# LSTM over 512 steps added to its input, split-fp16 matmuls

A Trainium2 kernel in raw Bass, and a series of changes to it. Each change is traced through the code, then its result is given.

The kernel runs a 512-step LSTM over a batch of 32 and adds each hidden state to x, with 512 hidden units laid out as four blocks of 32 rows on the 128 partitions. The sync engine loads x, eight steps at a time, into a four-slot ring, stores the results from the same slots, and moves each staged input projection into `xw`. The vector engine splits x and h into high and low fp16 parts, takes the low part of the weights, transposes x and h, and updates the cell; the tensor engine multiplies them into two gate banks and two projection banks. The scalar engine scales and rounds the weights, seeds each gate bank with its projection and computes the gate functions. Counted semaphores order every handover: transfers add 16, and compute instructions add 1.

## The reference

~~~python
import numpy as np
import jax
import jax.numpy as jnp
def _softmax(x, axis=-1):
    return jax.nn.softmax(x, axis=axis)
def _gelu(x):
    return jax.nn.gelu(x, approximate=True)
def _silu(x):
    return jax.nn.silu(x)
def _sigmoid(x):
    return jax.nn.sigmoid(x)
def _layernorm(x, axis=-1, eps=1e-05):
    m = jnp.mean(x, axis=axis, keepdims=True)
    v = jnp.var(x, axis=axis, keepdims=True)
    return (x - m) / jnp.sqrt(v + eps)
def _scatter_add(tgt, idx, src, axis=0):
    return tgt.at[idx].add(src)
def _segment_sum(src, seg, n):
    return jax.ops.segment_sum(src, seg, n)
kernel_name = 'mk_cond_resid_d1_seqx_r2_45fdf4'
def setup_inputs(seed: int=0):
    np.random.seed(seed)
    _w = jnp.asarray
    def _rec_inputs():
        import jax
        import jax.numpy as jnp
        _rk = jax.random.key(seed)
        x = -0.000125 + 0.9999 * jax.random.normal(jax.random.fold_in(_rk, 1), (32, 512, 512), jnp.float32)
        _lenS = 512 - jax.random.randint(jax.random.fold_in(_rk, 7), (32,), 0, max(1, 512 // 4) + 1, jnp.int32)
        _lenS2 = 512 - jax.random.randint(jax.random.fold_in(_rk, 8), (32,), 0, max(1, 512 // 4) + 1, jnp.int32)
        cond_1024 = -0.00493535 + 1.00056 * jax.random.normal(jax.random.fold_in(_rk, 11), (32, 512), jnp.float32)
        return (x, cond_1024)
    x, cond_1024 = _rec_inputs()
    def _L0_cond_setup():
        import jax, jax.numpy as jnp
        import numpy as np
        import math
        N, T, D, H = (64, 256, 512, 512)
        key = jax.random.key(seed)
        k1, k2, k3, k4 = jax.random.split(key, 4)
        x = jax.random.normal(k1, (N, T, D), dtype=jnp.float32)
        h0 = jax.random.normal(k2, (N, H), dtype=jnp.float32)
        Wx = jax.random.normal(k3, (D, 4 * H), dtype=jnp.float32) / math.sqrt(D)
        Wh = jax.random.normal(k4, (H, 4 * H), dtype=jnp.float32) / math.sqrt(H)
        b = jnp.zeros((4 * H,), dtype=jnp.float32)
        return {'x': x, 'h0': h0, 'Wx': Wx, 'Wh': Wh, 'b': b}
    _L0_cond_all = _L0_cond_setup()
    _L0_cond_in = {k: v for k, v in _L0_cond_all.items() if k in ('Wx', 'Wh', 'b')}
    del _L0_cond_all
    return {'x': x, 'cond_1024': cond_1024, 'L0_cond_Wx': _L0_cond_in['Wx'], 'L0_cond_Wh': _L0_cond_in['Wh'], 'L0_cond_b': _L0_cond_in['b']}
def reference(x, cond_1024, L0_cond_Wx, L0_cond_Wh, L0_cond_b):
    import jax
    import jax.numpy as jnp
    def _L0_cond_ref(x, h0, Wx, Wh, b):
        import jax, jax.numpy as jnp
        import numpy as np
        import math
        N, T, D, H = (64, 256, 512, 512)
        Hdim = h0.shape[1]
        c0 = jnp.zeros_like(h0)
        xW = jnp.einsum('ntd,dk->tnk', x, Wx) + b
        def step(carry, xw_t):
            prev_h, prev_c = carry
            a = xw_t + prev_h @ Wh
            i = jax.nn.sigmoid(a[:, :Hdim])
            f = jax.nn.sigmoid(a[:, Hdim:2 * Hdim])
            o = jax.nn.sigmoid(a[:, 2 * Hdim:3 * Hdim])
            g = jnp.tanh(a[:, 3 * Hdim:])
            next_c = f * prev_c + i * g
            next_h = o * jnp.tanh(next_c)
            return ((next_h, next_c), next_h)
        _, hs = jax.lax.scan(step, (h0, c0), xW)
        return jnp.transpose(hs, (1, 0, 2))
    x = x + _L0_cond_ref(x, cond_1024, L0_cond_Wx, L0_cond_Wh, L0_cond_b)
    return x
_drawn_inputs = setup_inputs
def setup_inputs(seed=0):
    import zlib
    import numpy as np
    out = dict(_drawn_inputs(seed))
    spreads = {'L0_cond_b': (0.0, 0.1)}
    factors = {}
    for name, (base, spread) in spreads.items():
        noise = np.random.default_rng([zlib.crc32(name.encode()), seed]).standard_normal(out[name].shape)
        drawn = base * np.exp(spread * noise) if base else spread * noise
        out[name] = jnp.asarray(drawn.astype(out[name].dtype))
    for name, factor in factors.items():
        out[name] = (out[name] * factor).astype(out[name].dtype)
    return out
~~~

## The kernel

This version passes the check below.

~~~python
from contextlib import ExitStack
import concourse.bass as bass
from concourse import mybir
ALU = mybir.AluOpType
ACT = mybir.ActivationFunctionType
F32 = mybir.dt.float32
F16 = mybir.dt.float16
P = 128
GATES = 4
WSCALE = 64.0
BODY = 8
SLOTS = 4
ITEM_AHEAD = 6
XT_AHEAD = 10
def lstm_residual(nc, x, h0, w_x, w_h, bias, out):
    N, T, D = x.shape
    H = h0.shape[1]
    J = D // P
    assert D == H and J * N == P and w_x.shape[1] == GATES * H
    G = GATES * P
    GROUP = P // N
    assert GROUP == J and BODY == 2 * GROUP
    RING = BODY * SLOTS
    CHUNKS = T // BODY
    TAIL = 2 * BODY
    assert T % BODY == 0 and T >= 2 * RING and XT_AHEAD < TAIL
    X_DMA = 16 * J
    MOVE_DMA = 16
    UNSCALE = 1.0 / WSCALE
    x_v = [x[:, :, j * P:(j + 1) * P] for j in range(J)]
    out_v = [out[:, :, j * P:(j + 1) * P] for j in range(J)]
    w_v = [w.rearrange("(j k e) g -> k j e g", j=J, k=J)[k] for w in (w_x, w_h) for k in range(J)]
    with ExitStack() as ctx:
        def sb(name, shape, dt):
            return ctx.enter_context(nc.sbuf_tensor(name, shape, dt))
        def psum(name, shape, dt):
            return ctx.enter_context(nc.psum_tensor(name, shape, dt))
        def sem(name):
            return ctx.enter_context(nc.semaphore(name))
        w_hi = sb("w_hi", [P, 2, J, J, G], F16)
        w_lo = sb("w_lo", [P, 2, J, J, G], F16)
        w_raw = sb("w_raw", [P, 2 * J, GATES * H], F32)
        bias_raw = sb("bias_raw", [P, J, G], F32)
        bias_sc = sb("bias_sc", [P, J, G], F32)
        x_ring = sb("x_ring", [P, RING * P], F32)
        h0_raw = sb("h0_raw", [P, P], F32)
        x_parts = sb("x_parts", [P, 2, P], F16)
        xT = sb("xT", [P, 2, 2, J, N, GROUP], F16)
        xw_stage = sb("xw_stage", [P, 2, G], F32)
        xw = sb("xw", [P, 2, GROUP, G], F32)
        h_hi = sb("h_hi", [P, P], F16)
        h_lo = sb("h_lo", [P, P], F16)
        h_full = sb("h_full", [P, P], F32)
        hT_hi = sb("hT_hi", [P, P], F16)
        hT_lo = sb("hT_lo", [P, P], F16)
        i_f = sb("i_f", [P, 2 * P], F32)
        g_gate = sb("g_gate", [P, P], F32)
        o_gate = sb("o_gate", [P, P], F32)
        c_state = sb("c_state", [P, P], F32)
        i_g = sb("i_g", [P, P], F32)
        f_c = sb("f_c", [P, P], F32)
        tanh_c = sb("tanh_c", [P, P], F32)
        gates = [psum(f"gates{p}", [P, G], F32) for p in range(2)]
        xw_ps = [psum(f"xw_ps{p}", [P, G], F32) for p in range(2)]
        w_loaded = [sem(f"w_loaded{n}") for n in range(2 * J)]
        bias_loaded = sem("bias_loaded")
        h0_loaded = sem("h0_loaded")
        w_hi_ready = sem("w_hi_ready")
        w_lo_ready = sem("w_lo_ready")
        bias_ready = sem("bias_ready")
        banks_open = sem("banks_open")
        c_zeroed = sem("c_zeroed")
        x_loaded = sem("x_loaded")
        out_stored = sem("out_stored")
        x_hi_ready = sem("x_hi_ready")
        x_lo_ready = sem("x_lo_ready")
        xT_ready = sem("xT_ready")
        xw_in_psum = sem("xw_in_psum")
        xw_staged = sem("xw_staged")
        xw_moved = [sem(f"xw_moved{p}") for p in range(2)]
        seeded = sem("seeded")
        gates_ready = sem("gates_ready")
        if_ready = sem("if_ready")
        g_ready = sem("g_ready")
        o_ready = sem("o_ready")
        i_g_ready = sem("i_g_ready")
        c_ready = sem("c_ready")
        tanh_c_ready = sem("tanh_c_ready")
        h_hi_ready = sem("h_hi_ready")
        h_full_ready = sem("h_full_ready")
        h_lo_ready = sem("h_lo_ready")
        hT_hi_ready = sem("hT_hi_ready")
        hT_lo_ready = sem("hT_lo_ready")
        out_ready = sem("out_ready")
        block = ctx.enter_context(nc.Block())
        def steps(engine, step):
            with nc.Fori(0, T - TAIL, BODY, engines=(engine,), hint_back_edge=True) as t0:
                for s in range(BODY):
                    step(t0 + s, s, TAIL)
            for t in range(T - TAIL, T):
                step(t, t % BODY, T - 1 - t)
        @block.sync
        def _(sp):
            def in_ring(j, slot):
                rows = x_ring[j * N:(j + 1) * N, bass.ds(slot * (BODY * P), BODY * P)]
                return rows.rearrange("n (t f) -> n t f", f=P)
            def load(slot, t0):
                for j in range(J):
                    sp.dma_start(in_ring(j, slot), x_v[j][:, bass.ds(t0, BODY), :]).then_inc(x_loaded, 16)
            def store(slot, t0):
                for j in range(J):
                    sp.dma_start(out_v[j][:, bass.ds(t0, BODY), :], in_ring(j, slot)).then_inc(out_stored, 16)
            def move(m, m8):
                j, group = m8 % GROUP, m8 // GROUP
                sp.wait_ge(xw_staged, m + 1)
                sp.dma_start(xw[j * N:(j + 1) * N, group, :, :], xw_stage[:, m8 % 2, :]
                             ).then_inc(xw_moved[m8 % 2], MOVE_DMA)
            def chunk(c, first=False, moves=BODY, loads=True):
                slot = (c + (SLOTS - 1)) % SLOTS
                t_in, t_out = (c + (SLOTS - 1)) * BODY, (c - 1) * BODY
                if not isinstance(c, int):
                    slot, t_in, t_out = sp.snap(slot), sp.snap(t_in), sp.snap(t_out)
                for s in range(BODY):
                    if s < moves:
                        move(c * BODY + s + ITEM_AHEAD, (s + ITEM_AHEAD) % BODY)
                    if s == 3 and not first:
                        sp.wait_ge(out_ready, c * BODY)
                        store(slot, t_out)
                    if s == BODY - 1 and loads:
                        if not first:
                            sp.wait_ge(out_stored, c * X_DMA)
                        load(slot, t_in)
            load(0, 0)
            for n in range(J):
                sp.dma_start(w_raw[:, n, :], w_v[n]).then_inc(w_loaded[n], 16)
            for j in range(J):
                src = bias.rearrange("(o g f) -> o g f", o=1, g=GATES)[:, :, j * P:(j + 1) * P]
                sp.dma_start(bias_raw[:, j, :].rearrange("p (g f) -> p g f", g=GATES),
                             src.broadcast_to([P, GATES, P])).then_inc(bias_loaded, 16)
            for n in range(J, 2 * J):
                sp.dma_start(w_raw[:, n, :], w_v[n]).then_inc(w_loaded[n], 16)
            sp.wait_ge(x_loaded, X_DMA)
            load(1, BODY)
            sp.wait_ge(x_loaded, 2 * X_DMA)
            load(2, 2 * BODY)
            for m in range(ITEM_AHEAD):
                move(m, m)
            chunk(0, first=True)
            with sp.Fori(1, CHUNKS - (SLOTS - 1)) as c:
                chunk(c)
            for c in range(CHUNKS - (SLOTS - 1), CHUNKS - 1):
                chunk(c, loads=False)
            chunk(CHUNKS - 1, moves=BODY - ITEM_AHEAD, loads=False)
            sp.wait_ge(out_ready, T)
            store((CHUNKS - 1) % SLOTS, T - BODY)
            sp.wait_ge(out_stored, CHUNKS * X_DMA)
        @block.tensor
        def _(pe):
            def recur(parity, k, stationary, w, last=False):
                for j in range(J):
                    mm = nc.tensor.matmul(gates[parity][j * N:(j + 1) * N, :], stationary[:, k * N:(k + 1) * N],
                                          w[:, 1, k, j, :], start=False, stop=last, skip_group_check=True)
                return mm
            def project(m8):
                j, group = m8 % GROUP, m8 // GROUP
                products = [(k, 0, w_hi) for k in range(J)] + [(k, 0, w_lo) for k in range(J)] \
                    + [(k, 1, w_hi) for k in range(J)]
                for n, (k, part, w) in enumerate(products):
                    mm = nc.tensor.matmul(xw_ps[m8 % 2][:, :],
                                          xT[:, group, part, k, :, :].rearrange("f n r -> f (n r)"),
                                          w[:, 0, k, j, :], start=(n == 0), stop=(n == len(products) - 1))
                return mm
            def step(t, s, left):
                now = t + 1 if isinstance(t, int) else pe.snap(t + 1)
                pe.wait_ge(seeded, now)
                pe.wait_ge(hT_hi_ready, now)
                for k in range(J):
                    recur(s % 2, k, hT_hi, w_hi)
                for k in range(J):
                    recur(s % 2, k, hT_hi, w_lo)
                pe.wait_ge(hT_lo_ready, now)
                for k in range(J):
                    mm = recur(s % 2, k, hT_lo, w_hi, last=(k == J - 1))
                mm.then_inc(gates_ready, 1)
                if left >= ITEM_AHEAD:
                    m8 = (s + ITEM_AHEAD) % BODY
                    if m8 % GROUP == 0:
                        pe.wait_ge(xT_ready, t + (ITEM_AHEAD + GROUP))
                    project(m8).then_inc(xw_in_psum, 1)
            pe.wait_ge(w_hi_ready, 1)
            for p in range(2):
                mm = nc.tensor.matmul(gates[p][:, :], w_hi[:, 0, 0, 0, 0:P], w_hi[:, 0, 0, 0, :],
                                      start=True, stop=True)
            mm.then_inc(banks_open, 1)
            pe.wait_ge(w_lo_ready, J)
            for m in range(ITEM_AHEAD):
                if m % GROUP == 0:
                    pe.wait_ge(xT_ready, m + GROUP)
                if m >= 2:
                    pe.wait_ge(xw_staged, m - 1)
                project(m).then_inc(xw_in_psum, 1)
            pe.wait_ge(w_lo_ready, 2 * J)
            pe.wait_ge(xw_staged, ITEM_AHEAD)
            steps(mybir.EngineType.PE, step)
        @block.scalar
        def _(act):
            def seed(t, s):
                if s % GROUP == 0:
                    for p in range(2):
                        act.wait_ge(xw_moved[p], (t + GROUP) * (MOVE_DMA // 2))
                nc.scalar.activation(gates[s % 2][:, :], xw[:, s // GROUP, s % GROUP, :],
                                     ACT.Copy).then_inc(seeded, 1)
            def step(t, s, left):
                act.wait_ge(gates_ready, t + 1)
                bank = gates[s % 2]
                nc.scalar.activation(i_f[:, :], bank[:, 0:2 * P], ACT.Sigmoid,
                                     scale=UNSCALE).then_inc(if_ready, 1)
                nc.scalar.activation(g_gate[:, :], bank[:, 3 * P:4 * P], ACT.Tanh,
                                     scale=UNSCALE).then_inc(g_ready, 1)
                nc.scalar.activation(o_gate[:, :], bank[:, 2 * P:3 * P], ACT.Sigmoid,
                                     scale=UNSCALE).then_inc(o_ready, 1)
                act.wait_ge(c_ready, t + 1)
                nc.scalar.activation(tanh_c[:, :], c_state[:, :], ACT.Tanh).then_inc(tanh_c_ready, 1)
                if left >= 2:
                    act.wait_ge(o_ready, t + 1)
                    seed(t + 2, (s + 2) % BODY)
            def split_hi(n):
                act.wait_ge(w_loaded[n], 16)
                src = w_raw[:, n, :].rearrange("p (g j f) -> p j g f", g=GATES, j=J)
                dst = w_hi[:, n // J, n % J, :, :].rearrange("p j (g f) -> p j g f", g=GATES)
                for j in range(J):
                    a = nc.scalar.activation(dst[:, j, :, :], src[:, j, :, :], ACT.Copy, scale=WSCALE)
                a.then_inc(w_hi_ready, 1)
            act.dma_start(h0_raw[:, :], h0.rearrange("n (j f) -> j n f", j=J)).then_inc(h0_loaded, 16)
            act.preload_act_table_set("sigmoid_and_others")
            for n in range(J):
                split_hi(n)
            act.wait_ge(bias_loaded, 16 * J)
            nc.scalar.activation(bias_sc[:, :, :], bias_raw[:, :, :], ACT.Copy, scale=WSCALE).then_inc(bias_ready, 1)
            for n in range(J, 2 * J):
                split_hi(n)
            act.wait_ge(banks_open, 1)
            seed(0, 0)
            seed(1, 1)
            steps(mybir.EngineType.Activation, step)
        @block.vector
        def _(dve):
            def in_ring(t):
                return x_ring[:, bass.ds((t % RING) * P, P)]
            def prepare_x(t, s):
                count = t + 1 if isinstance(t, int) else dve.snap(t + 1)
                nc.vector.tensor_copy(x_parts[:, 0, :], in_ring(t)).then_inc(x_hi_ready, 1)
                dve.wait_ge(x_hi_ready, count)
                nc.vector.tensor_tensor(x_parts[:, 1, :], in_ring(t), x_parts[:, 0, :],
                                        ALU.subtract).then_inc(x_lo_ready, 1)
                dve.wait_ge(x_lo_ready, count)
                nc.vector.transpose(xT[:, s // GROUP, :, :, :, s % GROUP],
                                    x_parts[:, :, :].rearrange("p a (k n) -> p a k n", k=J)).then_inc(xT_ready, 1)
            def stage(m, m8):
                dve.wait_ge(xw_in_psum, m + 1)
                if not isinstance(m, int) or m >= 2:
                    dve.wait_ge(xw_moved[m8 % 2], (m - m8 % 2) * (MOVE_DMA // 2))
                nc.vector.tensor_tensor(xw_stage[:, m8 % 2, :], xw_ps[m8 % 2][:, :], bias_sc[:, m8 % GROUP, :],
                                        ALU.add).then_inc(xw_staged, 1)
            def transpose_h(ready, part, to, done, count):
                dve.wait_ge(ready, count)
                nc.vector.transpose(to[:, :], part[:, :]).then_inc(done, 1)
            def step(t, s, left):
                now = t + 1 if isinstance(t, int) else dve.snap(t + 1)
                dve.wait_ge(if_ready, now)
                nc.vector.tensor_tensor(f_c[:, :], i_f[:, P:2 * P], c_state[:, :], ALU.mult)
                dve.wait_ge(g_ready, now)
                nc.vector.tensor_tensor(i_g[:, :], i_f[:, 0:P], g_gate[:, :], ALU.mult).then_inc(i_g_ready, 1)
                dve.wait_ge(i_g_ready, now)
                nc.vector.tensor_tensor(c_state[:, :], i_g[:, :], f_c[:, :], ALU.add).then_inc(c_ready, 1)
                dve.wait_ge(tanh_c_ready, now)
                if left:
                    nc.vector.tensor_tensor(h_hi[:, :], o_gate[:, :], tanh_c[:, :],
                                            ALU.mult).then_inc(h_hi_ready, 1)
                    transpose_h(h_hi_ready, h_hi, hT_hi, hT_hi_ready, t + 2)
                nc.vector.tensor_tensor(h_full[:, :], o_gate[:, :], tanh_c[:, :],
                                        ALU.mult).then_inc(h_full_ready, 1)
                dve.wait_ge(h_full_ready, now)
                if left:
                    nc.vector.tensor_tensor(h_lo[:, :], h_full[:, :], h_hi[:, :],
                                            ALU.subtract).then_inc(h_lo_ready, 1)
                    transpose_h(h_lo_ready, h_lo, hT_lo, hT_lo_ready, t + 2)
                if left >= ITEM_AHEAD:
                    stage(t + ITEM_AHEAD, (s + ITEM_AHEAD) % BODY)
                if left >= XT_AHEAD:
                    if (s + XT_AHEAD) % BODY == 0:
                        dve.wait_ge(x_loaded, (t + (XT_AHEAD + BODY)) * (X_DMA // BODY))
                    prepare_x(t + XT_AHEAD, (s + XT_AHEAD) % BODY)
                nc.vector.tensor_tensor(in_ring(t), in_ring(t), h_full[:, :], ALU.add).then_inc(out_ready, 1)
            def split_lo(n):
                dve.wait_ge(w_hi_ready, n + 1)
                src = w_raw[:, n, :].rearrange("p (g j f) -> p j g f", g=GATES, j=J)
                hi = w_hi[:, n // J, n % J, :, :].rearrange("p j (g f) -> p j g f", g=GATES)
                lo = w_lo[:, n // J, n % J, :, :].rearrange("p j (g f) -> p j g f", g=GATES)
                for j in range(J):
                    v = nc.vector.scalar_tensor_tensor(out=lo[:, j, :, :], in0=src[:, j, :, :], scalar=WSCALE,
                                                       in1=hi[:, j, :, :], op0=ALU.mult, op1=ALU.subtract)
                v.then_inc(w_lo_ready, 1)
            nc.vector.memset(c_state[:, :], 0.0).then_inc(c_zeroed, 1)
            dve.wait_ge(h0_loaded, 16)
            nc.vector.tensor_copy(h_hi[:, :], h0_raw[:, :]).then_inc(h_hi_ready, 1)
            transpose_h(h_hi_ready, h_hi, hT_hi, hT_hi_ready, 1)
            nc.vector.tensor_tensor(h_lo[:, :], h0_raw[:, :], h_hi[:, :], ALU.subtract).then_inc(h_lo_ready, 1)
            transpose_h(h_lo_ready, h_lo, hT_lo, hT_lo_ready, 1)
            dve.wait_ge(x_loaded, X_DMA)
            for t in range(2 * GROUP):
                if t:
                    dve.wait_ge(xT_ready, t)
                prepare_x(t, t)
                if t >= GROUP:
                    split_lo(t - GROUP)
            dve.wait_ge(bias_ready, 1)
            for m in range(GROUP):
                stage(m, m)
                split_lo(J + m)
            dve.wait_ge(x_loaded, 2 * X_DMA)
            for t in range(BODY, XT_AHEAD):
                dve.wait_ge(xT_ready, t)
                prepare_x(t, t % BODY)
            for m in range(GROUP, ITEM_AHEAD):
                stage(m, m)
            dve.wait_ge(c_zeroed, 1)
            steps(mybir.EngineType.DVE, step)
_INS = ['x', 'cond_1024', 'L0_cond_Wx', 'L0_cond_Wh', 'L0_cond_b']
def kernel(**inputs):
    import numpy as _np
    import concourse.bacc as _bacc
    from concourse import mybir as _mybir
    from concourse.bass_utils import run_bass_kernel_spmd as _run
    nc = _bacc.Bacc("TRN2", target_bir_lowering=False, num_devices=1)
    arrays, args = {}, []
    for name in _INS:
        a = _np.ascontiguousarray(inputs[name])
        arrays[f"in_{name}_dram"] = a
        args.append(nc.dram_tensor(f"in_{name}_dram", a.shape, _mybir.dt.from_np(a.dtype), kind="ExternalInput").ap())
    o = nc.dram_tensor("out_0_dram", inputs['x'].shape, _mybir.dt.float32, kind="ExternalOutput").ap()
    lstm_residual(nc, *args, o)
    r = _run(nc, [arrays], core_ids=[0])
    return r.results[0]["out_0_dram"]
~~~

## The check

Each version is built for the chip and then run in the instruction-level simulator with its race detector on. The run must end, and the outputs must be finite and agree with the reference within bounds. A version can fail by a data race (a PSUM bank conflict among them), a semaphore race, a deadlock, NaN or inf, wrong values, a read of memory that it has not written, or a refusal by the build. The simulator fills memory that was never written with NaN and refuses most reads of bytes that still belong to an earlier tile.

## Change 1, to the kernel above

~~~diff
--- before.py
+++ after.py
@@ -133,14 +133,10 @@
             load(0, 0)
             for n in range(J):
                 sp.dma_start(w_raw[:, n, :], w_v[n]).then_inc(w_loaded[n], 16)
-            for j in range(J):
-                src = bias.rearrange("(o g f) -> o g f", o=1, g=GATES)[:, :, j * P:(j + 1) * P]
-                sp.dma_start(bias_raw[:, j, :].rearrange("p (g f) -> p g f", g=GATES),
-                             src.broadcast_to([P, GATES, P])).then_inc(bias_loaded, 16)
+            sp.wait_ge(x_loaded, X_DMA)
+            load(1, BODY)
             for n in range(J, 2 * J):
                 sp.dma_start(w_raw[:, n, :], w_v[n]).then_inc(w_loaded[n], 16)
-            sp.wait_ge(x_loaded, X_DMA)
-            load(1, BODY)
             sp.wait_ge(x_loaded, 2 * X_DMA)
             load(2, 2 * BODY)
             for m in range(ITEM_AHEAD):
@@ -231,7 +227,12 @@
                 for j in range(J):
                     a = nc.scalar.activation(dst[:, j, :, :], src[:, j, :, :], ACT.Copy, scale=WSCALE)
                 a.then_inc(w_hi_ready, 1)
-            act.dma_start(h0_raw[:, :], h0.rearrange("n (j f) -> j n f", j=J)).then_inc(h0_loaded, 16)
+            for j in range(J):
+                act.dma_start(h0_raw[j * N:(j + 1) * N, :], h0[:, j * P:(j + 1) * P]).then_inc(h0_loaded, 16)
+            for j in range(J):
+                src = bias.rearrange("(o g f) -> o g f", o=1, g=GATES)[:, :, j * P:(j + 1) * P]
+                act.dma_start(bias_raw[:, j, :].rearrange("p (g f) -> p g f", g=GATES),
+                              src.broadcast_to([P, GATES, P])).then_inc(bias_loaded, 16)
             act.preload_act_table_set("sigmoid_and_others")
             for n in range(J):
                 split_hi(n)
@@ -302,7 +303,7 @@
                                                        in1=hi[:, j, :, :], op0=ALU.mult, op1=ALU.subtract)
                 v.then_inc(w_lo_ready, 1)
             nc.vector.memset(c_state[:, :], 0.0).then_inc(c_zeroed, 1)
-            dve.wait_ge(h0_loaded, 16)
+            dve.wait_ge(h0_loaded, 16 * J)
             nc.vector.tensor_copy(h_hi[:, :], h0_raw[:, :]).then_inc(h_hi_ready, 1)
             transpose_h(h_hi_ready, h_hi, hT_hi, hT_hi_ready, 1)
             nc.vector.tensor_tensor(h_lo[:, :], h0_raw[:, :], h_hi[:, :], ALU.subtract).then_inc(h_lo_ready, 1)
~~~

The change issues the bias loads from the scalar queue, splits the `h0_raw` load into `J` transfers with a matching wait, and puts `load(1, BODY)` ahead of the second half of the weights. Two things are to be checked: whether `h0_loaded` at `16 * J` means every row of `h0_raw` has landed, and whether the moved wait on `x_loaded` still separates the first two x loads.

The scalar queue issues `J` = 4 transfers into `h0_raw[j * N:(j + 1) * N, :]`, rows 0-31, 32-63, 64-95 and 96-127, each adding 16 to `h0_loaded`. They total 64, and the vector engine waits for `16 * J` = 64. The Trainium skill, "DMA: Bandwidth & Descriptors", says that only a transfer's full 16 means its data has landed; 64 needs the full 16 of all four, so every row is in place before `tensor_copy` reads it. Each block receives `h0[:, j * P:(j + 1) * P]`, the layout that the rearranged single load gave. The four bias transfers likewise bring `bias_loaded` to 64, and all are issued before the scalar engine waits for it.

`load(0, 0)` adds 4 * 16 = 64 to `x_loaded`. `load(1, BODY)` follows `sp.wait_ge(x_loaded, X_DMA)`, and `load(2, 2 * BODY)` follows the wait for 128, so a count of 64 can only come from the first load. The weights with n = 4 to 7 now follow a wait that transfers alone satisfy, and each still has its own `w_loaded[n]`.

Verdict: it passes the check.

Result: the version passed the check.

## Change 2, to the kernel above

~~~diff
--- before.py
+++ after.py
@@ -133,10 +133,6 @@
             load(0, 0)
             for n in range(J):
                 sp.dma_start(w_raw[:, n, :], w_v[n]).then_inc(w_loaded[n], 16)
-            for j in range(J):
-                src = bias.rearrange("(o g f) -> o g f", o=1, g=GATES)[:, :, j * P:(j + 1) * P]
-                sp.dma_start(bias_raw[:, j, :].rearrange("p (g f) -> p g f", g=GATES),
-                             src.broadcast_to([P, GATES, P])).then_inc(bias_loaded, 16)
             for n in range(J, 2 * J):
                 sp.dma_start(w_raw[:, n, :], w_v[n]).then_inc(w_loaded[n], 16)
             sp.wait_ge(x_loaded, X_DMA)
@@ -224,6 +220,11 @@
                 if left >= 2:
                     act.wait_ge(o_ready, t + 1)
                     seed(t + 2, (s + 2) % BODY)
+            def load_bias():
+                for j in range(J):
+                    src = bias.rearrange("(o g f) -> o g f", o=1, g=GATES)[:, :, j * P:(j + 1) * P]
+                    act.dma_start(bias_raw[:, j, :].rearrange("p (g f) -> p g f", g=GATES),
+                                  src.broadcast_to([P, GATES, P])).then_inc(bias_loaded, 16)
             def split_hi(n):
                 act.wait_ge(w_loaded[n], 16)
                 src = w_raw[:, n, :].rearrange("p (g j f) -> p j g f", g=GATES, j=J)
@@ -235,6 +236,8 @@
             act.preload_act_table_set("sigmoid_and_others")
             for n in range(J):
                 split_hi(n)
+                if n == 0:
+                    load_bias()
             act.wait_ge(bias_loaded, 16 * J)
             nc.scalar.activation(bias_sc[:, :, :], bias_raw[:, :, :], ACT.Copy, scale=WSCALE).then_inc(bias_ready, 1)
             for n in range(J, 2 * J):
~~~

The change moves the bias loads from the sync queue into a scalar-queue function, `load_bias`, called after `split_hi(0)`. Two things are to be checked: whether `bias_loaded` reaches `16 * J` from transfers issued before the scalar engine waits on it, and whether the `w_loaded` semaphores that `split_hi` waits on still rise without depending on the scalar engine's progress.

`load_bias` issues `J` = 4 transfers, one into each `bias_raw[:, j, :]`, and each adds 16 to `bias_loaded`, 64 in all. It is called once, at `n == 0`, between `split_hi(0)` and `split_hi(1)`. `act.wait_ge(bias_loaded, 16 * J)` comes after the loop in the same instruction stream, so the four transfers have been issued before the engine waits on them. The sync queue's bias loads are deleted, so 64 needs the full 16 of each of these four, and the activation into `bias_sc` reads a filled `bias_raw`.

The sync engine issues `load(0, 0)`, the weights with n = 0 to 3 and the weights with n = 4 to 7 with no wait among them. Its first wait is `sp.wait_ge(x_loaded, X_DMA)`, which the 4 * 16 = 64 of `load(0, 0)` meet. Each `w_loaded[n]` gets 16 from one transfer, none of which needs the scalar engine. `split_hi(0)` therefore passes, `load_bias` is reached, the remaining splits pass, and `bias_ready` rises to 1 for the vector engine.

Verdict: it passes the check.

Result: the version passed the check.

## Change 3, on top of change 1

~~~diff
--- before.py
+++ after.py
@@ -133,10 +133,14 @@
             load(0, 0)
             for n in range(J):
                 sp.dma_start(w_raw[:, n, :], w_v[n]).then_inc(w_loaded[n], 16)
+            for j in range(J):
+                src = bias.rearrange("(o g f) -> o g f", o=1, g=GATES)[:, :, j * P:(j + 1) * P]
+                sp.dma_start(bias_raw[:, j, :].rearrange("p (g f) -> p g f", g=GATES),
+                             src.broadcast_to([P, GATES, P])).then_inc(bias_loaded, 16)
+            for n in range(J, 2 * J):
+                sp.dma_start(w_raw[:, n, :], w_v[n]).then_inc(w_loaded[n], 16)
             sp.wait_ge(x_loaded, X_DMA)
             load(1, BODY)
-            for n in range(J, 2 * J):
-                sp.dma_start(w_raw[:, n, :], w_v[n]).then_inc(w_loaded[n], 16)
             sp.wait_ge(x_loaded, 2 * X_DMA)
             load(2, 2 * BODY)
             for m in range(ITEM_AHEAD):
~~~

The change puts the bias loads back on the sync queue, leaving those on the scalar queue in place, and returns `load(1, BODY)` to after the second half of the weights. Two things are to be checked: whether each region of `bias_raw` has all its writes ordered against each other and finished when `bias_loaded` reaches `16 * J`, and whether the two `x_loaded` waits still keep successive x loads apart.

In the version it starts from, the scalar queue already issues four bias transfers, one into each `bias_raw[:, j, :]`. The added sync loop issues four more into the same four regions. The scalar queue issues them after its four `h0_raw` loads, and the sync queue after four x loads and four weight loads. Neither block waits on `bias_loaded` before issuing, so the two writes of `bias_raw[:, 0, :]` can be in flight together. The Trainium skill, "DMA: Bandwidth & Descriptors", says that only a completion semaphore orders transfers, so this is an unordered write against a write.

Both writes carry the same bytes of `bias`, so their overlap alone would not change values on a chip. The count is a second fault: eight transfers bring `bias_loaded` to 128, and a wait for 64 can pass on both copies of regions 0 and 1 while regions 2 and 3 are missing. The write conflict is met first: both queues issue these transfers with no wait ahead of them, while the read into `bias_sc` comes after four weight splits and the wait for 64.

The `x_loaded` waits for 64 and 128 still separate the three x loads.

Verdict: it fails with a data race.

Result: the version failed with a data race.

~~~text
RaceCondition: Single-core race (core 0)
WRITE(bias_raw) without proper synchronization with prior op WRITE(bias_raw) that updates bias_loaded to 16, but this WRITE only waited on bias_loaded >= 0. Both are SDMA packets (numbered per (queue, engine) ring, over the whole run, in the order their producers registered them): prior is packets on HWDGE queue of Activation (qActDynamicHW) engines 0,1,2,3,4,5,6,7,8,9,10,11,12,13,14,15 (#4 on engine 0); current is packets on HWDGE queue of SP (qSPDynamicHW) engines 0,1,2,3,4,5,6,7,8,9,10,11,12,13,14,15 (#8 on engine 0): different DMA queues, and nothing but a waited semaphore orders packets a [cut]
[cut]
~~~

## Change 4, on top of change 1

~~~diff
--- before.py
+++ after.py
@@ -313,8 +313,9 @@
                 if t:
                     dve.wait_ge(xT_ready, t)
                 prepare_x(t, t)
-                if t >= GROUP:
-                    split_lo(t - GROUP)
+                if t == GROUP - 1:
+                    for n in range(J):
+                        split_lo(n)
             dve.wait_ge(bias_ready, 1)
             for m in range(GROUP):
                 stage(m, m)
~~~

The change runs all `J` of the first `split_lo` calls together after `prepare_x(GROUP - 1, GROUP - 1)`, instead of one after each of the next `GROUP` calls to `prepare_x`. Two things are to be checked: whether `w_hi_ready` can reach `J` without progress from the vector engine beyond that point, and whether `x_parts` stays protected between consecutive `prepare_x` calls by the `xT_ready` wait alone.

`split_lo(n)` waits for `w_hi_ready` at `n + 1`, so the four calls after `prepare_x(3, 3)` need counts 1 to 4. The scalar engine raises them in `split_hi(0)` to `split_hi(3)`, which wait only on `w_loaded[0]` to `w_loaded[3]`. The sync engine issues those four transfers right after `load(0, 0)`, before any wait. Ahead of the splits, the scalar stream holds only transfers and a table load. No step of that chain needs the vector engine, so `w_hi_ready` reaches 4 while it stands at the splits.

`prepare_x` writes `x_parts[:, 0, :]`, then `x_parts[:, 1, :]`, and its closing `nc.vector.transpose` reads both and adds 1 to `xT_ready`. For each `t` from 1 to 7, `dve.wait_ge(xT_ready, t)` precedes the next write, and a count of `t` means that transposes 0 to `t - 1` have finished. `split_lo` touches `w_raw`, `w_hi` and `w_lo` and never `x_parts`, so its place carries no part of that protection. `w_lo_ready` still reaches 4, and the tensor engine's wait for `J` passes.

Verdict: it passes the check.

Result: the version passed the check.
